# A change to a kernel

A Trainium2 kernel in raw Bass. Each change is traced through the code before it is run; then its result is given, and at the end why.

## The inputs

From the reference program:

~~~python
kernel_name = 'mk_prb_d1_jaxref_r8_2d1c0c'
~~~

The reference program's inputs, by name, type and shape:

~~~text
L0_attn_x: float32 [32, 256, 128]
L0_attn_wq: float32 [16, 128, 8]
L0_attn_bq: float32 [16, 1, 8]
L0_attn_wk: float32 [16, 128, 8]
L0_attn_bk: float32 [16, 1, 8]
L0_attn_wv: float32 [16, 128, 8]
L0_attn_bv: float32 [16, 1, 8]
L0_attn_wo: float32 [128, 128]
L0_attn_bo: float32 [128]
L0_ffn_W_r: float32 [128, 128]
L0_ffn_W_k: float32 [128, 128]
L0_ffn_W_v: float32 [128, 128]
L0_ffn_mu_r: float32 [128]
L0_ffn_mu_k: float32 [128]
~~~

## The kernel

This version passes the check below. Parts that the changes do not touch are left out, as marked.

~~~python
from contextlib import ExitStack
import concourse.bass as bass
from concourse import mybir
F32 = mybir.dt.float32
BF16 = mybir.dt.bfloat16
ALU = mybir.AluOpType
ACT = mybir.ActivationFunctionType
AX_X = mybir.AxisListType.X
P = 128
B, S, D = 32, 256, 128
H = 16
E = D // H
ST = S // P
SCALE = float(E) ** -0.5
EPS = 1e-5
G = 4
NG = H // G
SW = 32
VW = SW // 2
MW = VW + E + 1
Q_PARTS = "hhhmlm"
K_PARTS = "mlhhhm"
TERMS = len(Q_PARTS)
KS = TERMS * E
RG = P // 2
KE = KS + 3
Q_SLOTS = {"h": (0, 3, 1), "m": (3, 6, 2), "l": (4, 5, 1)}
K_SLOTS = {"h": (2, 5, 1), "m": (0, 6, 5), "l": (1, 2, 1)}
SPILLS = 5
HALF = H // 2
PR = HALF // 2
W_Q, W_K, W_V, W_O, W_R, W_KK, W_VV = range(7)
C_BQ, C_BK, C_BV, C_MUR, C_MUK = range(5)
T_FIRST, T_LAST = -4, B
TURN = 4
LOOP = (1, 7)
LEAD = 2
WARM = 9
MAX_BANK = (0, 1, 2, 0, 1, 2, 0, 1, 0, 2, 1, 0, 2, 1, 0, 2)
def before_in_bank(v):
    return next(i for i in (*range(v - 1, -1, -1), *range(H - 1, v, -1)) if MAX_BANK[i] == MAX_BANK[v])
def last_of_bank(b):
    return max(v for v in range(H) if MAX_BANK[v] == b)
def rows_of(u):
    return u // HALF, (u % HALF) // 2, u % 2
def split_attention_ffn_kernel(nc, x, weights, columns, bo, out):
    assert all(Q_PARTS[i] == p for p, s in Q_SLOTS.items() for i in range(*s))
    assert all(K_PARTS[i] == p for p, s in K_SLOTS.items() for i in range(*s))
    spill = nc.dram_tensor("spill", [2, 2, TERMS, P, S], BF16, kind="Internal").ap()
    with ExitStack() as ctx:
        def sb(name, shape, dt=F32):
            return ctx.enter_context(nc.sbuf_tensor(name, shape, dt))
        def psum(name, shape, dt=F32):
            return ctx.enter_context(nc.psum_tensor(name, shape, dt))
        def sem(name):
            return ctx.enter_context(nc.semaphore(name))
# ... lines 57 to 59 left out
        ident = sb("ident", [P, P])
# ... lines 61 to 69 left out
        xn = sb("xn", [P, ST, D])
# ... lines 71 to 84 left out
        inv_den = sb("inv_den", [P, ST * H])
        att = sb("att", [P, ST * H, E])
        dx = sb("dx", [P, S])
        mixed_x = [sb(f"mixed_x{i}", [P, 2, S]) for i in range(2)]
        gate = sb("gate", [P, ST * D])
        act_r = sb("act_r", [P, S])
        act_sq = sb("act_sq", [P, S])
        ffn = sb("ffn", [P, ST * D])
        x_bo = [sb(f"x_bo{i}", [P, ST, D]) for i in range(TURN)]
        rest = [sb(f"rest{i}", [P, ST * D]) for i in range(2)]
        projected = sb("projected", [P, ST * D])
        y = [sb(f"y{i}", [P, ST * D]) for i in range(2)]
        bank_max = [psum(f"bank_max{i}", [P, ST, S]) for i in range(3)]
        bank_exp = [psum(f"bank_exp{i}", [P, ST, S]) for i in range(2)]
        bank_val = psum("bank_val", [P, 2, S])
        misc = [psum(f"misc{i}", [P, 2 * S]) for i in range(2)]
        def exp_bank(u, live):
            return bank_exp[u % 2] if live(1) or u % 4 < 2 else bank_max[u % 2]
        def shift_in_bank(bank):
            return bank[0:2 * 3 * PR, 0:S // 2].bitcast(BF16)
        weights_in = sem("weights_in")
        bv_psum, bo_done = sem("bv_psum"), sem("bo_done")
        ident_zero, ident_made, consts_made = sem("ident_zero"), sem("ident_made"), sem("consts_made")
        k_filled = [sem(f"k_filled{i}") for i in range(2)]
        val_made = sem("val_made")
        x_in_done = [sem(f"x_in_done{i}") for i in range(TURN)]
        stats_done, moments_done, var_done, rstd_done = (sem("stats_done"), sem("moments_done"), sem("var_done"),
                                                         sem("rstd_done"))
        tables_in = sem("tables_in")
        xn_done, xn_t_psum, xn_t_done = sem("xn_done"), sem("xn_t_psum"), sem("xn_t_done")
        qk_psum = [sem(f"{a}_psum") for a in "qk"]
        h_done = [sem(f"{a}_h_done") for a in "qk"]
        qk_rest_done = [sem(f"{a}_rest_done") for a in "qk"]
        m_done, l_done = sem("m_done"), sem("l_done")
        spill_done = sem("spill_done")
        first_ops_in = sem("first_ops_in")
        ops_in = [sem(f"ops_in{i}") for i in range(2)]
        max_scores = [sem(f"max_scores{u}") for u in range(H)]
        max_done = [sem(f"max_done{u}") for u in range(H)]
# ... lines 124 to 127 left out
        shift_psum = [sem(f"shift_psum{i}") for i in range(2)]
        shift_done = [sem(f"shift_done{i}") for i in range(2)]
        shift_in = [sem(f"shift_in{i}") for i in range(2)]
        exp_scores = [sem(f"exp_scores{u}") for u in range(H)]
        exp_done = [sem(f"exp_done{u}") for u in range(H)]
        val_psum, val_done = sem("val_psum"), sem("val_done")
        mix_psum = [sem(f"mix_psum{g}") for g in range(NG)]
        mixed_first, mixed_done, tokens_psum = sem("mixed_first"), sem("mixed_done"), sem("tokens_psum")
        inv_done, att_done = sem("inv_done"), sem("att_done")
        att_t_psum, att_t_done, wo_psum = sem("att_t_psum"), sem("att_t_done"), sem("wo_psum")
        wo_done = sem("wo_done")
        dx_done, mu_dx_done, mix_tokens_done = sem("dx_done"), sem("mu_dx_done"), sem("mix_tokens_done")
        hidden_psum, gate_psum, act_r_done, gate_done = (sem("hidden_psum"), sem("gate_psum"), sem("act_r_done"),
                                                         sem("gate_done"))
        act_sq_done, ffn_psum, ffn_done = sem("act_sq_done"), sem("ffn_psum"), sem("ffn_done")
        x_bo_done, rest_done, y_done = sem("x_bo_done"), sem("rest_done"), sem("y_done")
        out_done = [sem(f"out_done{i}") for i in range(2)]
        N_WEIGHT_DMAS = 3
        def after(eng, semaphore, count):
            if not isinstance(count, int) or count > 0:
                eng.wait_ge(semaphore, count)
        def steps(eng, step, transfers=()):
            def straight(t):
                def n(d):
                    return min(t + d + 1, B)
                step(t, t % TURN, n, lambda d, m: 16 * m * n(d), lambda d: 16 * min((t + d) // 2 + 1, B // 2),
                     lambda d: 16 * min((t + d) // TURN + 1, B // TURN), lambda d: 0 <= t + d < B)
            for t in range(T_FIRST, TURN * LOOP[0]):
# ... lines 156 to 171 left out
        def _(sp):
            def load_x(b, parity):
                return sp.dma_start(x_in[parity][:, :, :], x_dram[b]).then_inc(x_in_done[parity], 16)
# ... lines 175 to 180 left out
            def load_ops(half, p, spilled, before):
                after(sp, spill_done, spilled)
                after(sp, ops_in[half], before)
                for r in range(2):
                    src = spill[p].rearrange("a s (e g pr) c -> g (s e) a (pr c)", e=E, pr=PR)[2 * half + r]
                    sp.dma_start(ops[p][RG * r:RG * r + KS, half], src).then_inc(ops_in[half], 16)
            def load_first_ops(p, spilled):
                after(sp, spill_done, spilled)
                for pairs, landed in ((slice(0, PR // 2), first_ops_in), (slice(PR // 2, PR), ops_in[0])):
                    for r in range(2):
                        src = spill[p].rearrange("a s (e g pr) c -> g (s e) a pr c", e=E, pr=PR)[r][:, :, pairs]
                        sp.dma_start(ops[p][RG * r:RG * r + KS, 0, :, pairs], src).then_inc(landed, 16)
            def load_shift(half, p, count, before):
                after(sp, shift_done[half], count)
                after(sp, shift_in[half], before)
                for r in range(2):
                    sp.dma_start(ops[p][RG * r + KS:RG * r + KE, half, 0],
                                 shift[half][3 * PR * r:3 * PR * (r + 1), :]).then_inc(shift_in[half], 16)
            def spill_l(p, n):
                slots = (Q_SLOTS["l"][0], TERMS + K_SLOTS["l"][0])
                sp.wait_ge(l_done, n(2))
                dst = spill[p].rearrange("a s p c -> (a s) p c")[slots[0]:slots[1] + 1:slots[1] - slots[0]]
                sp.dma_start(dst.rearrange("a p c -> p a c"), qk_l[:, :, :]).then_inc(spill_done, 16)
            def spill_part(p, part, tile, made, n):
                for a, slots in ((1, K_SLOTS[part]), (0, Q_SLOTS[part])):
                    sp.wait_ge(made[a], n(2))
                    dst = spill[p, a, slots[0]:slots[1]:slots[2]].rearrange("s p c -> p s c")
                    src = tile[:, a, :].unsqueeze(1).broadcast_to([P, len(range(*slots)), S])
                    sp.dma_start(dst, src).then_inc(spill_done, 16)
            def step(t, c, n, moved, paired, quad, live):
                p = c % 2
                if live(4) and live(0):
                    sp.wait_ge(x_bo_done, n(0))
                    sp.wait_ge(xn_done, n(0))
                    load_x(t + 4, c)
                if live(1):
                    after(sp, exp_scores[H - 1], n(-1))
                    load_ops(1, 1 - p, moved(1, SPILLS), moved(0, 2))
                if live(2):
                    after(sp, ops_in[0], moved(0, 2))
                    after(sp, ops_in[1], moved(0, 2))
                    after(sp, spill_done, moved(1, SPILLS))
                    spill_part(p, "h", qk_h, h_done, n)
                if live(0):
                    load_shift(1, p, n(0), moved(-1, 2))
                if live(2):
                    spill_part(p, "m", qk_m, (m_done, m_done), n)
                    spill_l(p, n)
                    after(sp, exp_scores[HALF - 1], n(0))
                    if not live(0):
                        sp.wait_ge(k_filled[p], 1)
                    if live(1):
                        load_ops(0, p, moved(2, SPILLS), moved(1, 2))
                    else:
                        load_first_ops(p, moved(2, SPILLS))
                if live(1):
                    load_shift(0, 1 - p, n(1), moved(0, 2))
                if live(-1):
                    sp.wait_ge(y_done, n(-1))
                    sp.dma_start(out_dram[t - 1], y[1 - p][:, :].rearrange("p (n d) -> p n d", n=ST)).then_inc(
                        out_done[1 - p], 16)
# ... lines 242 to 245 left out
        def _(pool):
            nc.gpsimd.memset(ident[:, :], 0.0).then_inc(ident_zero, 1)
            pool.wait_ge(ident_zero, 1)
            nc.gpsimd.affine_select(out=ident[:, :], in_=ident[:, :], compare_op=ALU.not_equal, fill=1.0, base=0,
# ... lines 250 to 262 left out
                pool.wait_ge(max_rest1[half], count)
                nc.gpsimd.tensor_tensor(part[1], max_rest[half][:, :, :, :], zero, ALU.add).then_inc(max_m[half], 1)
                pool.wait_ge(max_m[half], count)
                nc.gpsimd.tensor_tensor(part[2], max_rest[half][:, :, :, :], part[1],
                                        ALU.subtract).then_inc(max_split[half], 1)
            def step(t, c, n, moved, paired, quad, live):
                p = c % 2
                if live(3) and live(2):
                    pool.wait_ge(rstd_done, n(3))
                    after(pool, xn_t_psum, n(2))
                if live(2):
                    if not live(1):
                        pool.wait_ge(weights_in, 16 * N_WEIGHT_DMAS)
                        pool.wait_ge(bo_done, 1)
                    after(pool, rest_done, n(-2))
                    nc.gpsimd.tensor_tensor(x_bo[(c + 2) % TURN][:, :, :], x_in[(c + 2) % TURN][:, :, :],
                                            bo_all[:, :].unsqueeze(1).broadcast_to([P, ST, D]),
                                            ALU.add).then_inc(x_bo_done, 1)
                if live(3) and live(2):
                    for i in range(ST):
                        last = nc.gpsimd.tensor_scalar(xn[:, i, :], x_in[(c + 3) % TURN][:, i, :], moments[:, i, 0:1],
                                                       rstd[:, i:i + 1], ALU.subtract, ALU.mult)
                    last.then_inc(xn_done, 1)
                if live(2):
                    pool.wait_ge(qk_rest_done[0], n(2))
                    pool.wait_ge(qk_rest_done[1], n(2))
                    after(pool, spill_done, moved(1, SPILLS))
                if live(0):
                    pool.wait_ge(act_r_done, n(0))
                    after(pool, ffn_psum, n(-1))
                    nc.gpsimd.tensor_tensor(act_sq[:, :], act_r[:, :], act_r[:, :], ALU.mult).then_inc(act_sq_done, 1)
                if live(2) and live(1):
                    nc.gpsimd.tensor_copy(qk_m[:, :, :], qk_rest[:, :, :]).then_inc(m_done, 1)
# ... lines 296 to 307 left out
                if live(2):
                    src = xn_t[(c + 2) % TURN]
                    prev, cur = src[:, 0:S], src[:, 1:1 + S]
                    mix = mixed_x[p]
                    pool.wait_ge(xn_t_done, n(2))
                    after(pool, mu_dx_done, n(1))
                    nc.gpsimd.tensor_tensor(dx[:, :], cur, prev, ALU.subtract).then_inc(dx_done, 1)
# ... lines 315 to 338 left out
        def _(act):
            act.wait_ge(consts_made, 1)
            nc.scalar.activation(scratch[:, :], minus_half[:, :], ACT.Exp).then_inc(tables_in, 1)
            act.wait_ge(weights_in, 16 * N_WEIGHT_DMAS)
            def move_shift(half, bank, count, before):
                act.wait_ge(shift_psum[half], count)
                after(act, shift_in[half], before)
                nc.scalar.copy(shift[half][:, :], shift_in_bank(bank)).then_inc(shift_done[half], 1)
            def move_values(parity, bank, count):
                act.wait_ge(val_psum, count)
                nc.scalar.copy(val[parity][:, :, :, 0:3:2, 0:E].rearrange("p n k s e -> p (n k) s e"),
                               bank[:, 0:S].rearrange("p (k s e) -> p k s e", s=2, e=E)).then_inc(val_done, 1)
            def move_qk(a, bank, n, moved):
                act.wait_ge(qk_psum[a], n(2))
                after(act, qk_rest_done[a], n(1))
                if a == 1:
                    after(act, spill_done, moved(1, SPILLS))
                nc.scalar.activation(qk_h[:, a, :], bank[:, 0:S], ACT.Identity,
                                     bias=col[:, C_BQ + a:C_BQ + a + 1]).then_inc(h_done[a], 1)
            def step(t, c, n, moved, paired, quad, live):
                p = c % 2
                near, far = misc[p], misc[1 - p]
                if live(2):
                    move_qk(1, near, n, moved)
                    move_qk(0, far, n, moved)
                if live(0) and not live(-1):
                    act.wait_ge(hidden_psum, n(0))
                    nc.scalar.activation(act_r[:, :], far[:, S:2 * S], ACT.Relu).then_inc(act_r_done, 1)
                for u in range(H):
                    if live(0):
                        g = u // G
                        act.wait_ge(exp_scores[u], n(0))
                        if u % G == 0:
                            after(act, mix_psum[(g - 2) % NG], n(0) if g >= 2 else n(-1))
                        nc.scalar.activation(probs[g % 2][:, u % G, :, :], exp_bank(u, live)[:, :, :], ACT.Exp,
                                             scale=SCALE).then_inc(exp_done[u], 1)
                    if u == 1 and live(0):
                        move_shift(1, near, n(0), moved(-1, 2))
                    if u == 1 and live(-1):
                        act.wait_ge(mix_psum[NG - 1], n(-1))
                        rows = slice(1, 2) if live(0) else slice(0, 2)
                        nc.scalar.copy(mixed[:, rows, :], bank_val[:, rows, :]).then_inc(mixed_done, 1)
                    if u == 3 and live(0):
                        act.wait_ge(gate_psum, n(0))
                        after(act, ffn_done, n(-1))
                        nc.scalar.activation(gate[:, :], near[:, 0:S], ACT.Tanh, scale=0.5).then_inc(gate_done, 1)
                    if u == 7 and live(2) and not live(1):
                        act.wait_ge(val_made, 1)
                        move_values(p, near, n(2))
                    if u == 7 and (live(3) or live(-1)):
                        turned = xn_t[(c + 3) % TURN]
                        if live(3):
                            act.wait_ge(xn_t_psum, n(3))
                        if live(-1):
                            act.wait_ge(att_t_psum, n(-1))
                        if live(3) and live(-1):
                            nc.scalar.copy(turned[:, 1:1 + 2 * S], far[:, 0:2 * S]).then_inc(xn_t_done, 1)
                        elif live(3):
                            nc.scalar.copy(turned[:, 1:1 + S], far[:, 0:S]).then_inc(xn_t_done, 1)
                        else:
                            nc.scalar.copy(turned[:, 1 + S:1 + 2 * S], far[:, S:2 * S]).then_inc(att_t_done, 1)
                    if u == 9 and live(1):
                        move_shift(0, far, n(1), moved(0, 2))
                    if u == 11 and live(0) and live(1):
                        act.wait_ge(mix_psum[1], n(0))
                        after(act, tokens_psum, n(-1))
                        nc.scalar.copy(mixed[:, 0, :], bank_val[:, 0, :]).then_inc(mixed_first, 1)
                    if u == 11 and live(1) and live(0):
                        act.wait_ge(hidden_psum, n(1))
                        move_values(1 - p, far, n(1))
                    if u == 11 and live(-1) and live(0):
                        act.wait_ge(wo_psum, n(-1))
                        after(act, y_done, n(-2))
                        nc.scalar.copy(projected[:, :], near[:, 0:ST * D]).then_inc(wo_done, 1)
                    if u == 13 and live(1) and live(0):
                        after(act, act_sq_done, n(0))
                        nc.scalar.activation(act_r[:, :], far[:, S:2 * S], ACT.Relu).then_inc(act_r_done, 1)
            steps(act, step, (2, SPILLS))
        @block.vector
        def _(dve):
# ... lines 419 to 425 left out
            def fill_constants():
                nc.vector.tensor_scalar(w[:, W_VV, :], w[:, W_VV, :], 0.5, None, ALU.mult)
                nc.vector.tensor_copy(ident16[:, :], ident[:, :]).then_inc(consts_made, 1)
                for i in range(2):
                    blocks = val[i][:, :, :, :, :].rearrange("p n k b w -> p (n k) b w")
                    nc.vector.memset(blocks[:, :, :, 0:E], 0.0)
                    nc.vector.memset(blocks[:, :, :, E + 1:VW], 0.0)
                    nc.vector.memset(blocks[:, :, 1, E:E + 1], 0.0)
                    last = nc.vector.memset(blocks[:, :, 0:3:2, E:E + 1], 1.0)
                last.then_inc(val_made, 1)
            def take_high(a, bank, count, before):
                dve.wait_ge(h_done[a], count)
                after(dve, l_done, before)
                nc.vector.scalar_tensor_tensor(out=qk_rest[:, a, :], in0=bank[:, 0:S],
                                               scalar=col[:, C_BQ + a:C_BQ + a + 1], in1=qk_h[:, a, :],
                                               op0=ALU.add, op1=ALU.subtract).then_inc(qk_rest_done[a], 1)
            def normalise_first():
                dve.wait_ge(rstd_done, 1)
                for i in range(ST):
                    last = nc.vector.tensor_scalar(xn[:, i, :], x_in[0][:, i, :], moments[:, i, 0:1],
                                                   rstd[:, i:i + 1], ALU.subtract, ALU.mult)
                last.then_inc(xn_done, 1)
            def split_first():
                dve.wait_ge(qk_rest_done[0], 1)
                dve.wait_ge(qk_rest_done[1], 1)
                nc.vector.tensor_copy(qk_m[:, :, :], qk_rest[:, :, :]).then_inc(m_done, 1)
                dve.wait_ge(m_done, 1)
                nc.vector.tensor_tensor(qk_l[:, :, :], qk_rest[:, :, :], qk_m[:, :, :], ALU.subtract).then_inc(l_done, 1)
            def step(t, c, n, moved, paired, quad, live):
                p = c % 2
                near, far = misc[p], misc[1 - p]
                by_head = far[:, :].rearrange("p (k w) -> p k w", w=VW)
                for u in range(H):
                    v, ahead = (u + LEAD) % H, 1 + (u + LEAD) // H
                    if u == 11 and live(4):
                        dve.wait_ge(stats_done, n(4))
                        after(dve, xn_done, n(3))
                    if live(ahead):
                        hf, pr, r = rows_of(v ^ 1)
                        dve.wait_ge(max_scores[v], n(ahead))
                        if v % HALF == 0:
                            after(dve, max_split[hf], n(ahead - 1))
                        nc.vector.tensor_reduce(out=neg_max[hf][:, :, r, pr], in_=bank_max[MAX_BANK[v]][:, :, :], axis=AX_X,
                                                op=ALU.max, negate=True).then_inc(max_done[v], 1)
                    if u == 1 and live(2):
                        if live(0) and not live(-1):
                            dve.wait_ge(act_r_done, n(0))
                        take_high(0, far, n(2), n(1))
                        if not live(1):
                            split_first()
                    if u == 5 and live(-1):
                        dve.wait_ge(tokens_psum, n(-1))
                        nc.vector.reciprocal(inv_den[:, :], by_head[:, :, E]).then_inc(inv_done, 1)
                        dve.wait_ge(inv_done, n(-1))
                        after(dve, att_t_psum, n(-2))
                        nc.vector.tensor_tensor(att[:, :, :], by_head[:, :, 0:E],
                                                inv_den[:, :].unsqueeze(2).broadcast_to([P, ST * H, E]),
                                                ALU.mult).then_inc(att_done, 1)
                    if u == 7 and live(4):
                        dve.wait_ge(x_in_done[c], quad(4))
                        after(dve, moments_done, n(3))
                        for i in range(ST):
                            last = nc.vector.bn_stats(stats[:, i, :], x_in[c][:, i, :])
                        last.then_inc(stats_done, 1)
                    if u == 9 and live(0):
                        dve.wait_ge(ffn_psum, n(0))
                        dve.wait_ge(gate_done, n(0))
                        after(dve, rest_done, n(-1))
                        nc.vector.scalar_tensor_tensor(out=ffn[:, :], in0=gate[:, :], scalar=1.0,
                                                       in1=near[:, 0:S], op0=ALU.add,
                                                       op1=ALU.mult).then_inc(ffn_done, 1)
                    if u == 11 and live(4):
                        for i in range(ST):
                            last = nc.vector.bn_aggr(moments[:, i, :], stats[:, i, :])
                        last.then_inc(moments_done, 1)
                        if not live(3):
                            normalise_first()
                    if u == 11 and live(3) and not live(2):
                        dve.wait_ge(weights_in, 16 * N_WEIGHT_DMAS)
                        dve.wait_ge(bv_psum, 1)
                        nc.vector.tensor_tensor(bo_all[:, :], bo_all[:, :], bank_exp[1][:, 0, 0:D],
                                                ALU.add).then_inc(bo_done, 1)
                        dve.wait_ge(ident_made, 1)
                        fill_constants()
                    if u == 11 and live(-1) and not live(0):
                        dve.wait_ge(wo_psum, n(-1))
                        dve.wait_ge(rest_done, n(-1))
                        dve.wait_ge(out_done[1 - p], paired(-3))
                        nc.vector.tensor_tensor(y[1 - p][:, :], near[:, 0:ST * D], rest[1 - p][:, :],
                                                ALU.add).then_inc(y_done, 1)
                    if u == 15 and live(3):
                        take_high(1, far, n(3), n(2))
            steps(dve, step, (SPILLS,))
        @block.tensor
        def _(pe):
            pe.wait_ge(ident_made, 1)
            for _ in range(WARM):
                nc.tensor.matmul(misc[0][:, 0:P], ident[:, :], ident[:, :], start=True, stop=True)
            def keep_running(count):
                for _ in range(count):
                    nc.tensor.matmul(bank_exp[0][:, 0, 0:P], ident[:, :], ident[:, :], start=True, stop=True)
            def mix_values(g, count, before, parity):
                pe.wait_ge(exp_done[G * g + G - 1], count)
                if g == 0:
                    pe.wait_ge(val_done, count)
                    after(pe, mixed_done, before)
                fresh = g % 2 == 0
                for i in range(ST):
                    for j in range(G):
                        weights = val[parity][:, i, G * (g // 2) + j].rearrange("p b w -> p (b w)")
                        last = nc.tensor.matmul(bank_val[SW * j:SW * j + MW, g // 2, :],
                                                weights[:, 0:MW] if fresh else weights[:, VW:VW + MW],
                                                probs[g % 2][:, j, i, :], start=(fresh and i == 0),
                                                stop=(not fresh and i == ST - 1))
                last.then_inc(mix_psum[g], 1)
            def transpose_shift(half, bank):
                for st in range(ST):
                    last = nc.tensor.transpose(shift_in_bank(bank)[:, st * P:(st + 1) * P],
                                               max_parts[half][:, st].rearrange("p r j k -> p (r j k)"),
                                               ident16[:, :])
                last.then_inc(shift_psum[half], 1)
            def project_values(c, bank):
                for i in range(ST):
                    last = nc.tensor.matmul(bank[:, i * D:(i + 1) * D], xn_t[c % TURN][:, 1 + i * P:1 + (i + 1) * P],
                                            w[:, W_V, :], start=True, stop=True)
                last.then_inc(val_psum, 1)
            def project(c, n, live):
                moving = xn_t[(c + 3) % TURN][:, 1:1 + S]
                near, far = misc[c % 2], misc[1 - c % 2]
                if not live(2):
                    pe.wait_ge(weights_in, 16 * N_WEIGHT_DMAS)
                    nc.tensor.matmul(bank_exp[1][:, 0, 0:D], col[:, C_BV:C_BV + 1].broadcast_to([P, P]), w[:, W_O, :],
                                     start=True, stop=True).then_inc(bv_psum, 1)
                pe.wait_ge(xn_t_done, n(3))
                after(pe, val_done, n(1))
                if live(0):
                    after(pe, act_r_done, n(1))
                elif live(1):
                    pe.wait_ge(shift_done[0], n(1))
                elif live(2):
                    pe.wait_ge(val_done, n(2))
                if not live(1):
                    after(pe, qk_rest_done[0], n(2))
                nc.tensor.matmul(far[:, 0:S], w[:, W_K, :], moving, start=True, stop=True).then_inc(qk_psum[1], 1)
                after(pe, wo_done, n(-1))
                after(pe, ffn_done, n(0))
                if live(1) and not live(0):
                    pe.wait_ge(mix_tokens_done, n(1))
                    nc.tensor.matmul(near[:, S:2 * S], w[:, W_KK, :], mixed_x[1 - c % 2][:, 1, :],
                                     start=True, stop=True).then_inc(hidden_psum, 1)
                nc.tensor.matmul(near[:, 0:S], w[:, W_Q, :], moving, start=True, stop=True).then_inc(qk_psum[0], 1)
            def step(t, c, n, moved, paired, quad, live):
                p = c % 2
                near, far = misc[p], misc[1 - p]
                for u in range(H):
                    hf, pr, r = rows_of(u)
                    v, ahead = (u + LEAD) % H, 1 + (u + LEAD) // H
                    max_hf, max_pr, _ = rows_of(v)
                    if live(0):
                        if u % HALF == 0:
                            pe.wait_ge(shift_in[hf], moved(0, 2))
                        if live(1):
                            after(pe, exp_done[(u - 2) % H], n(0) if u >= 2 else n(-1))
                        elif u < 2:
                            pe.wait_ge(exp_done[u - 2 + H], n(-1))
                        elif u < 4:
                            pe.wait_ge(max_done[last_of_bank(u % 2)], n(0))
                        else:
                            pe.wait_ge(exp_done[u - 4], n(0))
                    if u == H - LEAD and live(2) and not live(1):
# ... lines 596 to 598 left out
                    if live(ahead):
                        if v == 0 and not live(ahead - 1):
                            pe.wait_ge(first_ops_in, 32)
                        elif v % HALF == 0 or (v == HALF // 2 and not live(ahead - 1)):
                            pe.wait_ge(ops_in[max_hf], moved(ahead, 2))
                        last_in_bank = before_in_bank(v)
                        after(pe, max_done[last_in_bank], n(ahead) if last_in_bank < v else n(ahead - 1))
# ... lines 606 to 632 left out
                    if u == 3 and live(0):
                        pe.wait_ge(shift_done[1], n(0))
                        for i in range(ST):
                            last = nc.tensor.matmul(near[:, i * D:(i + 1) * D],
                                                    mixed_x[p][:, 0, i * P:(i + 1) * P], w[:, W_R, :],
                                                    start=True, stop=True)
                        last.then_inc(gate_psum, 1)
                    if u == 3 and live(-1):
                        pe.wait_ge(mixed_done, n(-1))
                        after(pe, qk_rest_done[0], n(2))
                        after(pe, wo_done, n(-2))
                        for st in range(ST):
                            for i in range(2):
                                k = ST * st + i
                                last = nc.tensor.transpose(far[:, k * P:(k + 1) * P],
                                                           mixed[:, i, st * P:(st + 1) * P], ident[:, :])
                        last.then_inc(tokens_psum, 1)
                        if not live(0):
                            keep_running(4)
                    if u == 5 and live(0):
                        mix_values(0, n(0), n(-1), p)
                    if u == 7 and live(0):
                        pe.wait_ge(act_sq_done, n(0))
                        pe.wait_ge(gate_done, n(0))
                        for i in range(ST):
                            last = nc.tensor.matmul(near[:, i * D:(i + 1) * D], act_sq[:, i * P:(i + 1) * P],
                                                    w[:, W_VV, :], start=True, stop=True)
                        last.then_inc(ffn_psum, 1)
                    if u == 7 and live(2) and not live(1):
                        pe.wait_ge(qk_rest_done[1], n(2))
                        project_values(c + 2, near)
                    if u == 7 and live(3):
                        pe.wait_ge(xn_done, n(3))
                        after(pe, qk_rest_done[0], n(2))
                        after(pe, att_done, n(-1))
                        for i in range(ST):
                            last = nc.tensor.transpose(far[:, i * P:(i + 1) * P], xn[:, i, :], ident[:, :])
                        last.then_inc(xn_t_psum, 1)
                    if u == 7 and live(-1):
                        pe.wait_ge(att_done, n(-1))
                        for st in range(ST):
                            last = nc.tensor.transpose(far[:, S + st * P:S + (st + 1) * P],
                                                       att[:, st * H:(st + 1) * H].rearrange("p k e -> p (k e)"),
                                                       ident[:, :])
                        last.then_inc(att_t_psum, 1)
                        if not live(0):
                            keep_running(2)
                    if u == 9 and live(0):
                        mix_values(1, n(0), n(-1), p)
                    if u == 9 and live(1):
                        pe.wait_ge(max_split[0], n(1))
                        if live(3):
                            pe.wait_ge(xn_t_done, n(3))
                        else:
                            pe.wait_ge(att_t_done, n(-1) - (B - TURN))
                        after(pe, qk_rest_done[0], n(2))
                        if not live(0):
                            pe.wait_ge(consts_made, 2)
                        transpose_shift(0, far)
                    if u == 11 and live(1) and live(0):
                        pe.wait_ge(shift_done[0], n(1))
                        project_values(c + 1, far)
                        pe.wait_ge(mix_tokens_done, n(1))
                        nc.tensor.matmul(far[:, S:2 * S], w[:, W_KK, :], mixed_x[1 - p][:, 1, :],
                                         start=True, stop=True).then_inc(hidden_psum, 1)
                    if u == 11 and live(-1):
                        if live(3):
                            pe.wait_ge(xn_t_done, n(3))
                        else:
                            pe.wait_ge(att_t_done, n(-1) - (B - TURN))
                        after(pe, ffn_done, n(0))
                        att_t = xn_t[(c + 3) % TURN][:, 1 + S:1 + 2 * S]
                        for i in range(ST):
                            last = nc.tensor.matmul(near[:, i * D:(i + 1) * D], att_t[:, i * P:(i + 1) * P],
                                                    w[:, W_O, :], start=True, stop=True)
                        last.then_inc(wo_psum, 1)
                    if u == (13 if live(1) else 15) and live(0):
                        if live(1):
# ... lines 711 to 715 left out
def kernel(L0_attn_x, L0_attn_wq, L0_attn_bq, L0_attn_wk, L0_attn_bk, L0_attn_wv, L0_attn_bv, L0_attn_wo, L0_attn_bo,
# ... lines 717 to 720 left out
    def by_rows(a):
        return a.reshape(2, PR, 2, -1, E).transpose(3, 4, 0, 2, 1).reshape(-1, D)
    def by_strips(a):
        return a.reshape(2, 2, G, *a.shape[1:]).transpose(0, 2, 1, *range(3, a.ndim + 2)).reshape(a.shape)
    def by_heads(a):
        return by_strips(a).transpose(1, 0, 2).reshape(-1, D)
# ... lines 727 to 735 left out
    args = [nc.dram_tensor(name, a.shape, mybir.dt.from_np(a.dtype), kind="ExternalInput").ap()
            for name, a in arrays.items()]
    args.append(nc.dram_tensor("y_out", (B, S, D), F32, kind="ExternalOutput").ap())
# ... lines 739 to 742 left out
~~~

## The check

Each version is built for the chip and then run in the instruction-level simulator with its race detector on. The run must end, and the outputs must be finite and agree with the reference within bounds. A version can fail by a data race, a semaphore race, a deadlock, NaN or inf, wrong values, a read of memory that it has not written, or a refusal by the build. The simulator fills memory that was never written with NaN and refuses most reads of bytes that still belong to an earlier tile.

## Change 1, to the kernel above

~~~diff
--- before.py
+++ after.py
@@ -97,7 +97,7 @@
         bank_max = [psum(f"bank_max{i}", [P, ST, S]) for i in range(3)]
         bank_exp = [psum(f"bank_exp{i}", [P, ST, S]) for i in range(2)]
         bank_val = psum("bank_val", [P, 2, S])
-        misc = [psum(f"misc{i}", [P, 2 * S]) for i in range(2)]
+        misc = psum("misc", [P, 2, 2 * S])
         def exp_bank(u, live):
             return bank_exp[u % 2] if live(1) or u % 4 < 2 else bank_max[u % 2]
         def shift_in_bank(bank):
@@ -111,7 +111,8 @@
         stats_done, moments_done, var_done, rstd_done = (sem("stats_done"), sem("moments_done"), sem("var_done"),
                                                          sem("rstd_done"))
         tables_in = sem("tables_in")
-        xn_done, xn_t_psum, xn_t_done = sem("xn_done"), sem("xn_t_psum"), sem("xn_t_done")
+        xn_done, xn_t_done = sem("xn_done"), sem("xn_t_done")
+        xn_t_psum = [sem(f"xn_t_psum{r}") for r in range(2)]
         qk_psum = [sem(f"{a}_psum") for a in "qk"]
         h_done = [sem(f"{a}_h_done") for a in "qk"]
         qk_rest_done = [sem(f"{a}_rest_done") for a in "qk"]
@@ -134,7 +135,8 @@
         mix_psum = [sem(f"mix_psum{g}") for g in range(NG)]
         mixed_first, mixed_done, tokens_psum = sem("mixed_first"), sem("mixed_done"), sem("tokens_psum")
         inv_done, att_done = sem("inv_done"), sem("att_done")
-        att_t_psum, att_t_done, wo_psum = sem("att_t_psum"), sem("att_t_done"), sem("wo_psum")
+        att_t_done, wo_psum = sem("att_t_done"), sem("wo_psum")
+        att_t_psum = [sem(f"att_t_psum{r}") for r in range(2)]
         wo_done = sem("wo_done")
         dx_done, mu_dx_done, mix_tokens_done = sem("dx_done"), sem("mu_dx_done"), sem("mix_tokens_done")
         hidden_psum, gate_psum, act_r_done, gate_done = (sem("hidden_psum"), sem("gate_psum"), sem("act_r_done"),
@@ -269,7 +271,8 @@
                 p = c % 2
                 if live(3) and live(2):
                     pool.wait_ge(rstd_done, n(3))
-                    after(pool, xn_t_psum, n(2))
+                    after(pool, xn_t_psum[0], n(2))
+                    after(pool, xn_t_psum[1], n(2))
                 if live(2):
                     if not live(1):
                         pool.wait_ge(weights_in, 16 * N_WEIGHT_DMAS)
@@ -357,7 +360,7 @@
                                      bias=col[:, C_BQ + a:C_BQ + a + 1]).then_inc(h_done[a], 1)
             def step(t, c, n, moved, paired, quad, live):
                 p = c % 2
-                near, far = misc[p], misc[1 - p]
+                near, far = misc[:, p, :], misc[:, 1 - p, :]
                 if live(2):
                     move_qk(1, near, n, moved)
                     move_qk(0, far, n, moved)
@@ -384,21 +387,19 @@
                         nc.scalar.activation(gate[:, :], near[:, 0:S], ACT.Tanh, scale=0.5).then_inc(gate_done, 1)
                     if u == 7 and live(2) and not live(1):
                         act.wait_ge(val_made, 1)
+                        for r in range(2):
+                            act.wait_ge(xn_t_psum[r], n(3))
                         move_values(p, near, n(2))
                     if u == 7 and (live(3) or live(-1)):
                         turned = xn_t[(c + 3) % TURN]
-                        if live(3):
-                            act.wait_ge(xn_t_psum, n(3))
-                        if live(-1):
-                            act.wait_ge(att_t_psum, n(-1))
-                        if live(3) and live(-1):
-                            nc.scalar.copy(turned[:, 1:1 + 2 * S], far[:, 0:2 * S]).then_inc(xn_t_done, 1)
-                        elif live(3):
-                            nc.scalar.copy(turned[:, 1:1 + S], far[:, 0:S]).then_inc(xn_t_done, 1)
-                        else:
-                            nc.scalar.copy(turned[:, 1 + S:1 + 2 * S], far[:, S:2 * S]).then_inc(att_t_done, 1)
-                    if u == 9 and live(1):
-                        move_shift(0, far, n(1), moved(0, 2))
+                        after(act, ffn_psum, n(0))
+                        for r in range(2):
+                            after(act, xn_t_psum[r], n(3))
+                            after(act, att_t_psum[r], n(-1))
+                        cols = slice(0 if live(3) else S, 2 * S if live(-1) else S)
+                        nc.scalar.copy(turned[:, 1 + cols.start:1 + cols.stop].rearrange("p (n r c) -> p r n c", r=2, c=RG),
+                                       misc[:, :, S + cols.start // 2:S + cols.stop // 2].rearrange(
+                                           "p r (n c) -> p r n c", c=RG)).then_inc(xn_t_done if live(3) else att_t_done, 1)
                     if u == 11 and live(0) and live(1):
                         act.wait_ge(mix_psum[1], n(0))
                         after(act, tokens_psum, n(-1))
@@ -453,7 +454,7 @@
                 nc.vector.tensor_tensor(qk_l[:, :, :], qk_rest[:, :, :], qk_m[:, :, :], ALU.subtract).then_inc(l_done, 1)
             def step(t, c, n, moved, paired, quad, live):
                 p = c % 2
-                near, far = misc[p], misc[1 - p]
+                near, far = misc[:, p, :], misc[:, 1 - p, :]
                 by_head = far[:, :].rearrange("p (k w) -> p k w", w=VW)
                 for u in range(H):
                     v, ahead = (u + LEAD) % H, 1 + (u + LEAD) // H
@@ -477,7 +478,8 @@
                         dve.wait_ge(tokens_psum, n(-1))
                         nc.vector.reciprocal(inv_den[:, :], by_head[:, :, E]).then_inc(inv_done, 1)
                         dve.wait_ge(inv_done, n(-1))
-                        after(dve, att_t_psum, n(-2))
+                        after(dve, att_t_psum[0], n(-2))
+                        after(dve, att_t_psum[1], n(-2))
                         nc.vector.tensor_tensor(att[:, :, :], by_head[:, :, 0:E],
                                                 inv_den[:, :].unsqueeze(2).broadcast_to([P, ST * H, E]),
                                                 ALU.mult).then_inc(att_done, 1)
@@ -490,6 +492,10 @@
                     if u == 9 and live(0):
                         dve.wait_ge(ffn_psum, n(0))
                         dve.wait_ge(gate_done, n(0))
+                        if live(3):
+                            dve.wait_ge(xn_t_done, n(3))
+                        elif live(-1):
+                            dve.wait_ge(att_t_done, n(-1) - (B - TURN))
                         after(dve, rest_done, n(-1))
                         nc.vector.scalar_tensor_tensor(out=ffn[:, :], in0=gate[:, :], scalar=1.0,
                                                        in1=near[:, 0:S], op0=ALU.add,
@@ -520,7 +526,7 @@
         def _(pe):
             pe.wait_ge(ident_made, 1)
             for _ in range(WARM):
-                nc.tensor.matmul(misc[0][:, 0:P], ident[:, :], ident[:, :], start=True, stop=True)
+                nc.tensor.matmul(misc[:, 0, 0:P], ident[:, :], ident[:, :], start=True, stop=True)
             def keep_running(count):
                 for _ in range(count):
                     nc.tensor.matmul(bank_exp[0][:, 0, 0:P], ident[:, :], ident[:, :], start=True, stop=True)
@@ -551,7 +557,7 @@
                 last.then_inc(val_psum, 1)
             def project(c, n, live):
                 moving = xn_t[(c + 3) % TURN][:, 1:1 + S]
-                near, far = misc[c % 2], misc[1 - c % 2]
+                near, far = misc[:, c % 2, :], misc[:, 1 - c % 2, :]
                 if not live(2):
                     pe.wait_ge(weights_in, 16 * N_WEIGHT_DMAS)
                     nc.tensor.matmul(bank_exp[1][:, 0, 0:D], col[:, C_BV:C_BV + 1].broadcast_to([P, P]), w[:, W_O, :],
@@ -576,7 +582,7 @@
                 nc.tensor.matmul(near[:, 0:S], w[:, W_Q, :], moving, start=True, stop=True).then_inc(qk_psum[0], 1)
             def step(t, c, n, moved, paired, quad, live):
                 p = c % 2
-                near, far = misc[p], misc[1 - p]
+                near, far = misc[:, p, :], misc[:, 1 - p, :]
                 for u in range(H):
                     hf, pr, r = rows_of(u)
                     v, ahead = (u + LEAD) % H, 1 + (u + LEAD) // H
@@ -651,30 +657,40 @@
                             keep_running(4)
                     if u == 5 and live(0):
                         mix_values(0, n(0), n(-1), p)
-                    if u == 7 and live(0):
-                        pe.wait_ge(act_sq_done, n(0))
-                        pe.wait_ge(gate_done, n(0))
-                        for i in range(ST):
-                            last = nc.tensor.matmul(near[:, i * D:(i + 1) * D], act_sq[:, i * P:(i + 1) * P],
-                                                    w[:, W_VV, :], start=True, stop=True)
-                        last.then_inc(ffn_psum, 1)
                     if u == 7 and live(2) and not live(1):
                         pe.wait_ge(qk_rest_done[1], n(2))
                         project_values(c + 2, near)
                     if u == 7 and live(3):
                         pe.wait_ge(xn_done, n(3))
                         after(pe, qk_rest_done[0], n(2))
-                        after(pe, att_done, n(-1))
+                        after(pe, qk_rest_done[1], n(2))
+                    if u == 7 and live(0):
+                        pe.wait_ge(act_sq_done, n(0))
+                        pe.wait_ge(gate_done, n(0))
                         for i in range(ST):
-                            last = nc.tensor.transpose(far[:, i * P:(i + 1) * P], xn[:, i, :], ident[:, :])
-                        last.then_inc(xn_t_psum, 1)
+                            if i == ST - 1:
+                                after(pe, att_done, n(-1))
+                            last = nc.tensor.matmul(near[:, i * D:(i + 1) * D], act_sq[:, i * P:(i + 1) * P],
+                                                    w[:, W_VV, :], start=True, stop=True)
+                        last.then_inc(ffn_psum, 1)
+                    if u == 7 and live(3):
+                        for i in range(ST):
+                            for r in range(2):
+                                rows, k = slice(RG * r, RG * (r + 1)), S + i * RG
+                                last = nc.tensor.transpose(misc[:, r, k:k + RG], xn[rows, i, :], ident[rows, rows])
+                                if i == ST - 1:
+                                    last.then_inc(xn_t_psum[r], 1)
                     if u == 7 and live(-1):
-                        pe.wait_ge(att_done, n(-1))
+                        if not live(0):
+                            pe.wait_ge(att_done, n(-1))
                         for st in range(ST):
-                            last = nc.tensor.transpose(far[:, S + st * P:S + (st + 1) * P],
-                                                       att[:, st * H:(st + 1) * H].rearrange("p k e -> p (k e)"),
-                                                       ident[:, :])
-                        last.then_inc(att_t_psum, 1)
+                            for r in range(2):
+                                rows, k = slice(RG * r, RG * (r + 1)), S + (ST + st) * RG
+                                last = nc.tensor.transpose(misc[:, r, k:k + RG],
+                                                           att[rows, st * H:(st + 1) * H].rearrange("p k e -> p (k e)"),
+                                                           ident[rows, rows])
+                                if st == ST - 1:
+                                    last.then_inc(att_t_psum[r], 1)
                         if not live(0):
                             keep_running(2)
                     if u == 9 and live(0):
~~~

### Trace

**Step 1. The hunks in order.**
- `misc`: two tensors `[P, 512]` become one `[P, 2, 512]` F32; PSUM.
- `xn_t_psum` becomes two semaphores, indexed by row half.
- `att_t_psum` likewise.
- Pool: the wait before writing `xn` names both halves.
- ACT `near, far` become slices of `misc`.
- ACT u == 7: two waits before `move_values`; one merged copy from both halves of `misc`, with a wait on `ffn_psum`. The `u == 9` block that called `move_shift(0, far, n(1), moved(0, 2))` is removed.
- DVE `near, far`; the `att` write waits on both `att_t_psum`.
- DVE u == 9: a wait on `xn_t_done` or `att_t_done` before `ffn`.
- PE warm-up operand, `project`, `step`: new slices.
- PE u == 7: reordered; transposes split over 64-row halves into `misc[:, r, ...]`; waits on `qk_rest_done[1]` and `att_done` moved.

**Step 2. Size and banks of `misc`.** Is the merged tensor still bank-aligned? Each `[:, i, :]` is 512 F32 = 2048 bytes, one bank. The others take 256 × 2 × 4 = 2048 bytes each: 3 + 2 + 1 = 6 banks, and `misc` adds 2, giving 8. No matmul output crosses a bank, since every write names one index of the middle dim. `shift_in_bank(bank)` slices `[0:48, 0:128]` of the two-dimensional view and bitcasts it, as it did on the tensor. The space closes at 8 banks.

**Step 3. Split transposes: values.** Do the addresses agree between PE and ACT? For `xn`, `k = S + i * RG` gives columns 256..319 and 320..383 in bank r. For `att`, `S + (ST + st) * RG` gives 384..447 and 448..511. ACT with live(3) only has `cols = slice(0, 256)` and reads `misc[:, :, 256:384]`, viewed as r, n, c with n = 2 and c = 64. The output `turned[:, 1:257]` as `(n r c)` puts token n·128 + r·64 + c where it belongs. With live(-1) only, `cols = slice(256, 512)` reads 384:512. With both, n = 4 over 256:512. `ident[rows, rows]` for r = 1 is the lower diagonal block, an identity, starting at partition 64 like its data. The two row tiles write different banks, which is what the Trainium skill's PSUM page asks of concurrent row tiles. Values and geometry agree.

**Step 4. Trip t = -3.** p = 1. live(3) and live(4) hold. PE waits `xn_done >= n(3) = 1`, met by `normalise_first` at t = -4. The `qk_rest_done` counts are n(2) = 0, skipped. PE raises `xn_t_psum[0]` and `[1]` to 1. On ACT, `after(act, ffn_psum, n(0))` has count -2, skipped; both `xn_t_psum` waits pass at 1, and the copy raises `xn_t_done` to 1. The added waits stop nothing here.

**Step 5. Trip t = -2.** p = 0. PE waits `qk_rest_done[1] >= 1`, runs `project_values(c + 2, near)`, then waits `xn_done >= 2`. Can Pool reach that? It needs `rstd_done >= 2` and `xn_t_psum[0], [1] >= n(2) = 1`, met in step 4. Does ACT read `near` while PE transposes into it? ACT first waits `xn_t_psum[r] >= n(3) = 2` for both halves, so PE has finished with both banks; then come `move_values` and the copy. `project` has the waits `xn_t_done` and, in its `elif live(2)` branch, `val_done`, before its next writes. No conflict appears in this trip.

**Step 6. Trip t = -1, the transposes.** p = 1. PE now writes both banks at u = 7. The earlier readers are ACT `move_qk` on `near` and `far`, each followed by DVE `take_high`, whose counts `qk_rest_done[0] >= 2` and `qk_rest_done[1] >= 2` PE awaits. That closes both banks.

**Step 7. Trip t = -1, the shift.** PE at u = 9 runs `transpose_shift(0, far)` and raises `shift_psum[0]` to 1. Who consumes it? `move_shift` is the helper with `.then_inc(shift_done[half], 1)`. Its callers in the old ACT step were `move_shift(1, near, ...)` at u == 1 and `move_shift(0, far, ...)` at u == 9. The diff deletes the second and adds no call at another u. The ACT step is printed from its first line to `steps(act, step, (2, SPILLS))`, so no unseen ACT step line can hold it. Could an omitted line on another engine raise `shift_done[0]`? In the passing version the ACT call once per batch already supplied exactly the count n(1) that `load_shift` waits for; nothing in the diff adds another producer. So `shift_done[0]` stays at 0.

**Step 8. Who waits on it.** In the same trip SP reaches `load_shift(0, 1 - p, n(1), moved(0, 2))`, whose first wait is `shift_done[0] >= 1`. The count is 1, so `after` emits it. SP stops there. `shift_in[0]` then stays at 0. At t = 0, u = 0, PE does `pe.wait_ge(shift_in[hf], moved(0, 2))`, that is `shift_in[0] >= 32`, with SP as its only printed source. PE stops there at the latest. Possibly earlier: `project` for t = -1 takes `elif live(1)` and waits `shift_done[0] >= 1`; its call lines are among those left out, but the result does not depend on them. At t = 0, u = 11 PE would wait on `shift_done[0] >= 1` again.

**Step 9. Can anything break the wait?** ACT at t = 0 waits `exp_scores[0] >= 1` from PE, which is stopped. DVE and Pool depend on ACT and PE for their next counts. SP is in order and cannot pass its wait to store an output. No engine can move on to produce the missing increment, and no later trip contains it either.

**Step 10. The steady-state places, briefly.** DVE at u == 9 awaits `xn_t_done` before reading `near`, and ACT awaits `ffn_psum` before its copy, so the PE write, ACT copy and DVE read of the `near` bank form a chain. `att_done` moved before the last ffn matmul still precedes the row-half transposes into the `far` bank on PE's ordered matmuls. With live(0) false, the explicit wait remains. These trips are not reached anyway.

**Step 11. Weighing.** The new layout, its two-bank copy and its early ordering hold up in the warm-up trips. The lost ACT call for half 0 leaves a wait that no schedule can meet, from t = -1 on, before the first batch's `exp_scores`. No conflict or bad value shows before that point. The forecast is a run that stops with SP and PE waiting.

Verdict before the run: it deadlocks (chance of passing: 3 in 100).

### Result

The version deadlocked.

~~~text
DeadlockException: Deadlock detected!
simulate(): machine quiescent with 17 timeline(s) still parked — deadlock:
  The program has branches, so an instruction said to be still to come may never run.
  Core 0: PE is stuck at I-3138 (Matmult, kernel.py:575): shift_done0 (Sem176) is 0 and must be >= 1. Nothing found on this core adds to it.
  Core 0: SP is stuck at I-95 (DMACopy, kernel.py:199): shift_done0 (Sem176) is 0 and must be >= 1. Nothing found on this core adds to it.
  Core 0: DVE is stuck at I-2302 (EventSemaphore, just before kernel.py:440): k_h_done (Sem125) is 2 and must be >= 3. ACT I-1324 (Activation, kernel.py:359) would add 1, but comes 1 instruction after I-1323, where ACT is stuck; 9 more instructions would add to it.
  Core 0: ACT is stuck at I-1323 (EventSemaphore, just before kernel.py:359): k_psum (Sem123) is 2 and must be >= 3. PE I-3138 (Matmult, kernel.py:575) would add 1, but PE is stuck at it; 9 more instructions would add to it.
  Core 0: PL is stuck at I-670 (EventSemaphore, just before kernel.py:296): q_rest_done (Sem126) is 2 and must be >= 3. DVE I-2311 (TensorScalarPtr, kernel.py:440) would add 1, but comes 5 instructions after I-2302, where DVE is stuck; 9 more instructions would add to it.
~~~

## Trying a fix

Steps 7 and 8 found this: `shift_done0` (Sem176) is 0 and must be >= 1 for PE I-3138 and SP I-95, with nothing adding to it. The repair must restore ACT's half-0 `move_shift` after the merged copy, at u == 9, beside PE's `transpose_shift(0, far)`.

~~~diff
--- before.py
+++ after.py
@@ -401,4 +401,6 @@
                                        misc[:, :, S + cols.start // 2:S + cols.stop // 2].rearrange(
                                            "p r (n c) -> p r n c", c=RG)).then_inc(xn_t_done if live(3) else att_t_done, 1)
+                    if u == 9 and live(1):
+                        move_shift(0, far, n(1), moved(0, 2))
                     if u == 11 and live(0) and live(1):
                         act.wait_ge(mix_psum[1], n(0))
~~~

Each batch again gets one `shift_done[0]` increment, which releases `project`, `load_shift` and the wait at u == 11. PE transposes the shift only after the merged copy has raised `xn_t_done` or `att_t_done`, and overwrites `far` only after `shift_done[0]`. The remaining risk is a bank conflict in the steady trips, never reached before; there the waits on `ffn_psum`, `ffn_done` and `att_done` appear to order every printed access. A pass is likely. Chance of passing: 89 in 100.

The patched version passed the check.

The run confirms the repair in the simulator, through the steady trips too; the patched version was not run on a chip. The patch cures the fault and keeps the change except its deletion. "must restore" with "at u == 9" is too strong: by the printed waits, straight after the merged copy or at u == 10 would also do, though neither was run. "every printed access" does not rest on the three named waits alone: DVE's `ffn` also needs `xn_t_done` or `att_t_done`. The claim about overwriting `far` also rests on PE lines that are left out; for those only the run speaks.

## Why change 1 failed

The rule comes from the code and the message: a wait whose increment no instruction issues cannot end. Before the change, ACT's call of `move_shift` for half 0, once a batch, supplied that increment through `.then_inc(shift_done[half], 1)`. A chip would hang too; the Trainium skill's page on debugging hangs lists unsatisfiable semaphore waits as a usual cause.

The trace in hindsight. The forecast of a deadlock was right; step 7 decided it by finding the deleted ACT call, and step 8 followed it to SP.

False steps:
- Step 1, "waits on `qk_rest_done[1]` and `att_done` moved": only the `att_done` wait moved. `after(pe, qk_rest_done[1], n(2))` is a new wait, and the older one before `project_values` stays where it was.
- Step 2, "`[0:48, 0:128]`": PR is 4, so 2 * 3 * PR is 24 rows.
- Step 8, "At t = 0, u = 11 PE would wait on `shift_done[0] >= 1` again": n(1) at t = 0 is 2.
- Step 9, "ACT at t = 0 waits `exp_scores[0] >= 1`": ACT stops earlier, in `move_qk`, needing `k_psum` at 3 with 2 reached.

Step 8 left open whether PE stops in `project`, whose call lines are left out; the message settles that it does. The deadlock says nothing of the steady-state trips in step 10, but the patched version keeps that layout and passed.

To carry over. When a change removes or rewrites lines, list each semaphore increment in the removed lines, those inside helper calls included, and check that the increments left can still meet each remaining wait.
